# Embedding lookup, compressed interaction network layers and a top perceptron

A Trainium2 kernel in raw Bass, and a series of changes to it. Each change is traced through the code, then its result is given.

The kernel gathers embedding rows on `pool`, passes them through DRAM scratch so that shifted copies can be reloaded, and runs three interaction layers over 16 chunks of 512 columns, then a small perceptron. `dve` forms products in `z` and `z_ps`, `act` rounds those at positions 1 to 3 into `z_hi`, `pool` and `dve` subtract to get `z_lo`, and `pe` accumulates three matmuls per split tile in PSUM. The split weights of the first two layers go in the same way into `w_hi` and `w_lo` before `dve` forms its first product, and those of the third layer near the end. For the third layer, Gram products are staged in `gram`, stored to `gram_scratch` by `sp` and reloaded in sixteen blocks at the end. Each engine has its own program, and counting semaphores such as `formed`, `rounded`, `subtracted`, `used` and `gram_stored` order every exchange.

## The inputs

The reference program's inputs, by name, type and shape:

~~~text
dense_ctx: float32 [512, 16]
ids: int32 [512, 64]
tbl_0: float32 [1000, 16]
tbl_1: float32 [1250, 16]
tbl_2: float32 [125000, 16]
tbl_3: float32 [1000, 16]
tbl_4: float32 [12500, 16]
tbl_5: float32 [125000, 16]
tbl_6: float32 [1250, 16]
tbl_7: float32 [125000, 16]
tbl_8: float32 [125000, 16]
tbl_9: float32 [125000, 16]
tbl_10: float32 [12500, 16]
tbl_11: float32 [1000, 16]
tbl_12: float32 [125000, 16]
tbl_13: float32 [125000, 16]
tbl_14: float32 [125000, 16]
tbl_15: float32 [1000, 16]
tbl_16: float32 [12500, 16]
tbl_17: float32 [125000, 16]
tbl_18: float32 [1250, 16]
tbl_19: float32 [1250, 16]
tbl_20: float32 [1250, 16]
tbl_21: float32 [125000, 16]
tbl_22: float32 [1000, 16]
tbl_23: float32 [125000, 16]
tbl_24: float32 [125000, 16]
tbl_25: float32 [1250, 16]
tbl_26: float32 [125000, 16]
tbl_27: float32 [1250, 16]
tbl_28: float32 [1250, 16]
tbl_29: float32 [12500, 16]
tbl_30: float32 [12500, 16]
tbl_31: float32 [12500, 16]
tbl_32: float32 [12500, 16]
tbl_33: float32 [125000, 16]
tbl_34: float32 [12500, 16]
tbl_35: float32 [12500, 16]
tbl_36: float32 [1000, 16]
tbl_37: float32 [1250, 16]
tbl_38: float32 [1000, 16]
tbl_39: float32 [12500, 16]
tbl_40: float32 [1000, 16]
tbl_41: float32 [1250, 16]
tbl_42: float32 [1250, 16]
tbl_43: float32 [1000, 16]
tbl_44: float32 [1250, 16]
tbl_45: float32 [1250, 16]
tbl_46: float32 [12500, 16]
tbl_47: float32 [12500, 16]
tbl_48: float32 [1250, 16]
tbl_49: float32 [1000, 16]
tbl_50: float32 [1000, 16]
tbl_51: float32 [12500, 16]
tbl_52: float32 [12500, 16]
tbl_53: float32 [1000, 16]
tbl_54: float32 [1000, 16]
tbl_55: float32 [1000, 16]
tbl_56: float32 [1000, 16]
tbl_57: float32 [1250, 16]
tbl_58: float32 [1000, 16]
tbl_59: float32 [1000, 16]
tbl_60: float32 [1250, 16]
tbl_61: float32 [1250, 16]
tbl_62: float32 [1250, 16]
tbl_63: float32 [1250, 16]
W_top1: float32 [400, 512]
b_top1: float32 [512]
W_top2: float32 [512, 256]
b_top2: float32 [256]
W_top3: float32 [256, 1]
L0_rec_W0: float32 [128, 4096]
L0_rec_b0: float32 [128]
L0_rec_W1: float32 [128, 8192]
L0_rec_b1: float32 [128]
L0_rec_W2: float32 [128, 8192]
L0_rec_b2: float32 [128]
~~~

## The kernel

This version passes the check below. Parts that the changes do not touch are left out, as marked.

~~~python
from contextlib import ExitStack
import numpy as np
import concourse.bass as bass
from concourse import mybir
F32 = mybir.dt.float32
F32R = mybir.dt.float32r
I32 = mybir.dt.int32
ALU = mybir.AluOpType
ACT = mybir.ActivationFunctionType
AX = mybir.AxisListType
P = 128
BATCH, FIELDS, EMBED, HID, DENSE = 512, 64, 16, 128, 16
COLS = 512
CHUNK_B = COLS // EMBED
CHUNKS = BATCH // CHUNK_B
HALF_B = CHUNK_B // 2
SHIFTS = 8
PAIR_SHIFTS = 4
QUAD = 4
GROUP_B = P // EMBED
BLOCKS = CHUNK_B // GROUP_B
X0_ROWS = 3 * FIELDS
X1_ROWS = HID + SHIFTS
L2_GROUPS = SHIFTS * SHIFTS // QUAD // QUAD
GROUPS = 1 + L2_GROUPS
ALL_GROUPS = CHUNKS * GROUPS
SPLIT_UNITS = 3
L1_SPLIT = SPLIT_UNITS * QUAD
L2_SPLIT = L2_GROUPS * SPLIT_UNITS * QUAD
SPLIT_TILES = L1_SPLIT + L2_SPLIT
L1_PLAIN, L2_PLAIN = QUAD, L2_GROUPS * QUAD
Z_SLOT = {0: 0, 1: 1, 3: 2}
SPLIT_SLOT = {1: 0, 3: 1, 2: 2}
L1_PAIR = {1: 0, 0: 1, 2: 2, 3: 3}
COPIES = PAIR_SHIFTS + SHIFTS
LAND_SLOTS = 3
LANDED = 2 * 16
W2_PART = 16
F_BLOCK = 8
HALF_BLOCKS = FIELDS // F_BLOCK
GRAM_BLOCKS = 2 * HALF_BLOCKS
PLAIN_BLOCKS = W2_PART // F_BLOCK
TOP1, TOP2 = 512, 256
PIECE = COLS // HID
L1_PIECES, SPLIT_PIECES = L1_SPLIT // PIECE, SPLIT_TILES // PIECE
PLAIN_PIECES = (slice(0, COLS), slice(COLS, (L1_PLAIN + 1) * HID))
def piece(weights, k):
    return weights[:, k * PIECE:(k + 1) * PIECE, :].rearrange("p t o -> p (t o)")
def is_plain(k):
    return k % HALF_BLOCKS < PLAIN_BLOCKS
def splits_before(k):
    return sum(not is_plain(n) for n in range(k))
class Chunk:
    def __init__(self, n, r):
        self.n, self.r = n, r
        self.par = r % 2
    def plus(self, k):
        return Chunk(self.n, self.r + k)
    def is_(self, number):
        return isinstance(self.n, int) and 2 * self.n + self.r == number
    def count(self, per_chunk, more=0):
        if isinstance(self.n, int):
            return per_chunk * (2 * self.n + self.r) + more
        return self.n * (2 * per_chunk) + (per_chunk * self.r + more)
    def turn(self, per_turn, more=0):
        if isinstance(self.n, int):
            return per_turn * (self.n + self.r // 2) + more
        return self.n * per_turn + (per_turn * (self.r // 2) + more)
class Group:
    def __init__(self, chunk, j, k=None):
        self.chunk, self.j, self.k = chunk, j, k
        self.is_first = chunk.is_(0) and j == -1
    def count(self, per_group, more=0):
        return self.chunk.count(GROUPS * per_group, per_group * (1 + self.j) + more)
    def copies(self, more=0):
        return self.chunk.count(COPIES, PAIR_SHIFTS + self.k + more)
    def land_slot(self, n):
        return (PAIR_SHIFTS + self.k + n) % LAND_SLOTS
    def landed(self, n):
        return self.chunk.count(LANDED * COPIES // LAND_SLOTS, LANDED * ((PAIR_SHIFTS + self.k + n) // LAND_SLOTS + 1))
def layer1_group(c):
    if c.is_(0):
        return Group(c, -1, -PAIR_SHIFTS)
    if c.is_(1):
        return Group(c.plus(-1), 0, 0)
    return Group(c.plus(-1), 2, 4)
def layer2_group(c, i):
    if c.is_(0):
        return Group(c, i + 1, PAIR_SHIFTS + 2 * i)
    if i < 2 or c.is_(CHUNKS - 1):
        return Group(c, i, 2 * i)
    return Group(c, i + 1, PAIR_SHIFTS + 2 * i)
def build(nc, ids, field_info, tables, dense, w0a, w0b, w0a_split, w0b_split, w1, w1_split, w2, bias, wt1, wt1d, bt1, wt2, bt2, wt3, ident, mask, out):
    x0_scratch = nc.dram_tensor("x0_scratch", (CHUNKS, X0_ROWS, COLS), F32, kind="Internal").ap()
    x1_scratch = nc.dram_tensor("x1_scratch", (CHUNKS, X1_ROWS, COLS), F32, kind="Internal").ap()
    gram_scratch = nc.dram_tensor("gram_scratch", (HID, HALF_BLOCKS, 2 * CHUNKS, F_BLOCK * HALF_B), F32, kind="Internal").ap()
    with ExitStack() as ctx:
        def sb(name, shape, dt=F32):
            return ctx.enter_context(nc.sbuf_tensor(name, shape, dt))
        def ps(name, shape):
            return ctx.enter_context(nc.psum_tensor(name, shape, F32))
        def sem(name):
            return ctx.enter_context(nc.semaphore(name))
        def sb_twice(name, other, shape):
            with nc.sbuf_tensor(other, shape, F32) as whole:
                pass
            return ctx.enter_context(nc.sbuf_tensor(name, shape, F32R)), whole
# ... lines 108 to 145 left out
        def gram_view(b):
            return b.rearrange("p q (h n) -> p (q h) n", h=CHUNKS // QUAD).rearrange("p c (f b) -> p c f b", f=F_BLOCK)
        gram_buffers = [gram_view(b) for b in (z[:, 0], z[:, 1], z[:, 2], x0_shift[:, 1, 0:QUAD], x0_shift[:, 1, QUAD:])]
        GRAM_BUFFERS = len(gram_buffers)
        gram_hi, gram_lo = ([gram_view(b[:, slot]) for slot in range(len(SPLIT_SLOT))] for b in (z_hi, z_lo))
        GRAM_SLOTS = len(gram_hi)
# ... lines 152 to 158 left out
        x0t_ps = ps("x0t_ps", [P, 2 * BLOCKS, FIELDS])
        def stage_of(k):
            return stage[k if k < L1_PIECES else (k - L1_PIECES) % len(stage)]
        stage = [z_ps[:, 0, :], z_ps[:, 1, :], acc2[:, :], turn_gram_ps[:, :],
# ... lines 163 to 178 left out
        landed = [sem(f"landed_{s}") for s in range(LAND_SLOTS)]
        copied, squared = sem("copied"), sem("squared")
        formed = sem("formed")
        halves_formed = sem("halves_formed")
        rounded = sem("rounded")
        halves_rounded = sem("halves_rounded")
        subtracted = sem("subtracted")
        halves_split = sem("halves_split")
        used = sem("used")
        half_used = sem("half_used")
        x2_turned, x0_turned, gram_done = (sem(s) for s in ("x2_turned", "x0_turned", "gram_done"))
        x1_ready, x2_ready, x2t_ready, gram_staged = (sem(s) for s in ("x1_ready", "x2_ready", "x2t_ready", "gram_staged"))
        sum1_ready, sum2_ready, sum3_ready, block_ready = (sem(s) for s in ("sum1_ready", "sum2_ready", "sum3_ready", "block_ready"))
        bias3_ready = sem("bias3_ready")
        gram_loaded = [sem(f"gram_loaded_{s}") for s in range(GRAM_BUFFERS)]
        gram_used, sp_passed = sem("gram_used"), sem("sp_passed")
        top1_done, top2_done, top3_done = sem("top1_done"), sem("top2_done"), sem("top3_done")
        h1_ready, h2_ready, y_ready, y_stored = sem("h1_ready"), sem("h2_ready"), sem("y_ready"), sem("y_stored")
        block = ctx.enter_context(nc.Block())
        @block.sync
        def _(sp):
            def at(*offsets):
                return [x if isinstance(x, int) else sp.compute_val(x) for x in offsets]
            def wait_all(*waits):
                for s, value in [(s, at(value)[0]) for s, value in waits]:
                    sp.wait_ge(s, value)
                sp.sem_inc(sp_passed, 1)
            sp.dma_start(ids_sb, ids).then_inc(ids_in, 16)
            sp.dma_start(info_sb[:, :], field_info).then_inc(ids_in, 16)
            sp.dma_start(w_whole[:, 0:L1_SPLIT, :], w0a_split).then_inc(w0_in, 16)
            sp.dma_start(w0b_split_stage, w0b_split).then_inc(w0_in, 16)
            sp.dma_start(w0_sb[:, :, :], w0a).then_inc(w0_in, 16)
            sp.dma_start(w0b_stage, w0b).then_inc(w0_in, 16)
            sp.dma_start(w_whole[:, L1_SPLIT:, :], w1_split).then_inc(w1_split_in, 16)
            for t, s in ((bias_sb, bias), (ident_sb, ident), (mask_sb, mask)):
                sp.dma_start(t[:, :], s).then_inc(const_in, 16)
            sp.dma_start(w1_sb[:, :, :], w1).then_inc(w1_in, 16)
            def store_x0(c):
                offsets = at(*(c.count(X0_ROWS * COLS, s * (COLS // 2)) for s in range(2)))
                wait_all((gathered[c.par], c.turn(16 * HALF_B, 16 * HALF_B)))
                for s in range(2):
                    src = emb[s * FIELDS:(s + 1) * FIELDS, c.par, :].rearrange("p (r n) -> p r n", r=1)
# ... lines 221 to 223 left out
            def load_copies(c, first, end, loaded, *waits):
                offset, = at(c.count(X0_ROWS * COLS, first * SHIFTS * COLS))
                wait_all(*waits)
                sp.dma_start(x0_shift[:, c.par, first:end], bass.AP(
                    x0_scratch.tensor, offset,
                    [[COLS, P], [SHIFTS * COLS, end - first], [1, COLS]])).then_inc(loaded[c.par], 16)
            def load_x0(c):
                waits = [(x0_stored[c.par], c.turn(32, 32))]
                if not (c.is_(0) or c.is_(1)):
                    waits.append((halves_formed, Group(c.plus(-2), 4).count(2, 2)))
                load_copies(c, 1, 5, x0_loaded, *waits)
            def load_x0_rest(c):
                load_copies(c, 5, SHIFTS, x0_rest_loaded)
            def load_x0_base(c):
                if c.is_(0) or c.is_(1):
                    load_copies(c, 0, 1, x0_rest_loaded)
                else:
                    load_copies(c, 0, 1, x0_rest_loaded,
                                (x0_turned, c.count(1, -1)))
            def load_pair(c, m):
# ... lines 244 to 252 left out
                for half in range(2):
                    sp.dma_start(land[half * FIELDS:(half + 1) * FIELDS, slot, :], bass.AP(
                        x0_scratch.tensor, offsets[half], [[COLS, FIELDS], [1, COLS]])).then_inc(landed[slot], 16)
            def store_x1(c):
                offsets = at(c.count(X1_ROWS * COLS), c.count(X1_ROWS * COLS, HID * COLS))
                wait_all((x1_ready, c.count(1, 1)))
                for offset, n in zip(offsets, (HID, SHIFTS)):
                    sp.dma_start(bass.AP(x1_scratch.tensor, offset, [[COLS, n], [1, COLS]]),
                                 x1[0:n, :]).then_inc(x1_stored, 16)
            def load_shift(c, i):
                g, n = layer2_group(c, i // 2), i % 2
                offset, = at(c.count(X1_ROWS * COLS, i * COLS))
                waits = [(copied, g.copies(n - LAND_SLOTS + 1))]
                if i == 0:
                    waits.append((x1_stored, c.count(32, 32)))
                wait_all(*waits)
                sp.dma_start(land[:, g.land_slot(n), :], bass.AP(
                    x1_scratch.tensor, offset, [[COLS, P], [1, COLS]])).then_inc(landed[g.land_slot(n)], LANDED)
            def store_gram(c, half):
                offset, = at(c.count(2 * F_BLOCK * HALF_B, half * F_BLOCK * HALF_B))
                wait_all((gram_staged, c.count(BLOCKS, 2 * half + 2)))
                sp.dma_start(bass.AP(gram_scratch.tensor, offset,
                                     [[2 * CHUNKS * FIELDS * HALF_B, HID], [2 * CHUNKS * F_BLOCK * HALF_B, HALF_BLOCKS],
                                      [1, F_BLOCK * HALF_B]]),
                             gram[:, :, :].rearrange("p (k f) b -> p k (f b)", f=F_BLOCK)).then_inc(gram_stored, 16)
            def round_(c, near_end=False):
                prev, nxt = c.plus(-1), c.plus(1)
                load_x0(nxt)
                load_x0_rest(nxt)
                load_pair(nxt, 0)
                load_pair(nxt, 1)
                load_x0_base(nxt)
                if not c.is_(1):
                    store_gram(c.plus(-2), 1)
                load_pair(nxt, 2)
                load_pair(nxt, 3)
                for i in range(4, SHIFTS):
                    load_shift(c, i)
                store_gram(prev, 0)
                store_x1(nxt)
                for i in range(LAND_SLOTS):
                    load_shift(nxt, i)
                load_shift(nxt, 3)
                if not near_end:
                    store_x0(c.plus(2))
# ... lines 298 to 322 left out
                load_shift(c1, i)
            store_x0(c0.plus(2))
            round_(c1)
            with sp.Fori(0, (CHUNKS - 4) // 2) as n:
                round_(Chunk(n, 2))
                round_(Chunk(n, 3))
            end = Chunk(0, CHUNKS - 1)
            round_(end.plus(-1), near_end=True)
            for par in range(2):
                sp.wait_ge(x0_stored[par], 16 * CHUNKS)
            sp.dma_start(dense_sb, dense).then_inc(top_in, 16)
            sp.wait_ge(halves_formed, Group(end.plus(-1), 4).count(2, 2))
            sp.wait_ge(x0_turned, CHUNKS - 1)
            sp.dma_start(wt1_sb, wt1).then_inc(top_in, 16)
            sp.dma_start(wt1d_sb, wt1d).then_inc(top_in, 16)
            sp.dma_start(w2_parts[0], w2[:, 0:W2_PART, :]).then_inc(w2_in[0], 16)
            def load_gram(k):
                half, fb = k // HALF_BLOCKS, k % HALF_BLOCKS
                sp.dma_start(gram_buffers[k % GRAM_BUFFERS].rearrange("p c f b -> p (c f b)"), bass.AP(
                    gram_scratch.tensor, (fb * 2 + half) * CHUNKS * F_BLOCK * HALF_B,
                    [[2 * CHUNKS * FIELDS * HALF_B, HID], [1, CHUNKS * F_BLOCK * HALF_B]],
                )).then_inc(gram_loaded[k % GRAM_BUFFERS], 16)
            def reload_gram(k):
                old = k - GRAM_BUFFERS
                if is_plain(old):
                    sp.wait_ge(gram_used, old + 1)
                else:
                    sp.wait_ge(gram_split, splits_before(old) + 1)
                load_gram(k)
            def load_w2(part, groups_used):
                sp.wait_ge(used, Group(end, groups_used).count(4))
                sp.dma_start(w2_parts[part], w2[:, part * W2_PART:(part + 1) * W2_PART, :]).then_inc(w2_in[part], 16)
            for i in range(4, SHIFTS - 1):
                load_shift(end, i)
            store_gram(end.plus(-2), 1)
            load_shift(end, SHIFTS - 1)
            load_w2(1, 1)
            load_w2(2, 2)
            store_gram(end.plus(-1), 0)
            load_w2(3, 3)
            sp.wait_ge(copied, CHUNKS * COPIES)
            sp.dma_start(wt2_sb, wt2).then_inc(wt2_in, 16)
            sp.wait_ge(gram_stored, 2 * 16 * (CHUNKS - 2))
            sp.wait_ge(used, QUAD * ALL_GROUPS)
            load_gram(0)
            store_gram(end.plus(-1), 1)
            load_gram(1)
            load_gram(2)
            store_gram(end, 0)
            sp.wait_ge(x0_turned, CHUNKS)
            load_gram(3)
            load_gram(4)
            reload_gram(5)
            reload_gram(6)
            store_gram(end, 1)
            reload_gram(7)
            sp.wait_ge(gram_stored, 2 * 16 * CHUNKS)
            for k in range(HALF_BLOCKS, GRAM_BLOCKS):
                reload_gram(k)
            sp.wait_ge(y_ready, 1)
            sp.dma_start(out.rearrange("b o -> o b"), y_sb).then_inc(y_stored, 16)
            sp.wait_ge(y_stored, 16)
            sp.wait_ge(x1_stored, 32 * CHUNKS)
        @block.gpsimd
        def _(pool):
            def begin_gathers(c):
                pool.wait_ge(rows_copied, c.count(1, 1))
                pool.sem_inc(gather_begun, 1)
            def gather(c, js):
                for j in js:
                    pool.indirect_dma_start(
                        out=emb[:, c.par, j * EMBED:(j + 1) * EMBED], out_offset=None, in_=tables,
                        in_offset=bass.IndirectOffsetOnAxis(ap=rows_chunk[:, c.par, j:j + 1], axis=0),
                    ).then_inc(gathered[c.par], 16)
            def low_part(g, pos):
                slot = SPLIT_SLOT[pos]
                pool.wait_ge(rounded, g.count(2, (pos + 1) // 2))
                pool.tensor_tensor(z_lo[:, slot], z[:, Z_SLOT[pos]], z_hi[:, slot].bitcast(F32),
                                   ALU.subtract).then_inc(subtracted, 1)
            def round_(c, look_up=True, groups=GROUPS):
                done = 0
                for j in range(groups):
                    for pos in (1, 3):
                        low_part(Group(c, j), pos)
                        if look_up and done == 0:
                            begin_gathers(c.plus(2))
                        if look_up:
                            upto = -(-HALF_B * (2 * j + pos // 2 + 1) // (2 * groups))
                            gather(c.plus(2), range(done, upto))
                            done = upto
            for c in (Chunk(0, 0), Chunk(0, 1)):
                begin_gathers(c)
                gather(c, range(HALF_B))
            low_part(layer1_group(Chunk(0, 0)), 3)
            with pool.Fori(0, (CHUNKS - 2) // 2) as n:
                round_(Chunk(n, 0))
                round_(Chunk(n, 1))
            round_(Chunk(0, CHUNKS - 2), look_up=False)
            round_(Chunk(0, CHUNKS - 1), look_up=False, groups=L2_GROUPS)
        @block.vector
        def _(dve):
            dve.wait_ge(ids_in, 32)
            for part, cols in enumerate((slice(0, 2 * HALF_B), slice(2 * HALF_B, CHUNKS * HALF_B))):
                step = 3 * part
                dve.tensor_scalar(ids_tmp[:, cols], ids_sb[:, cols], 0.0, info_sb[:, 0:1], ALU.is_lt, ALU.mult).then_inc(rows_step, 1)
                dve.wait_ge(rows_step, step + 1)
                dve.tensor_tensor(rows_f[:, cols], ids_tmp[:, cols], ids_sb[:, cols], ALU.add).then_inc(rows_step, 1)
                dve.wait_ge(rows_step, step + 2)
                dve.tensor_scalar(ids_tmp[:, cols], rows_f[:, cols], 0.0, info_sb[:, 1:2], ALU.max, ALU.min).then_inc(rows_step, 1)
                dve.wait_ge(rows_step, step + 3)
                dve.tensor_scalar(rows[:, cols], ids_tmp[:, cols], info_sb[:, 2:3], None, ALU.add).then_inc(rows_ready, 1)
            w0_flat = w0_sb[:, :, :].rearrange("p t o -> p (t o)")
            for k in range(L1_PIECES):
                dve.wait_ge(w0_staged, k + 1)
                dve.tensor_tensor(stage[k], piece(w_whole, k), stage[k], ALU.add).then_inc(w0_summed, 1)
            for k, cols in enumerate(PLAIN_PIECES):
                bank = stage[L1_PIECES + k][:, 0:cols.stop - cols.start]
                dve.wait_ge(w0_staged, L1_PIECES + k + 1)
                dve.tensor_tensor(w0_flat[:, cols], w0_flat[:, cols], bank, ALU.add).then_inc(w0_summed, 1)
            for k in range(SPLIT_PIECES):
                dve.wait_ge(w_rounded, k + 1)
                dve.tensor_tensor(piece(w_lo, k), stage_of(k), piece(w_hi, k).bitcast(F32),
                                  ALU.subtract).then_inc(w_split, 1)
            dve.wait_ge(const_in, 48)
            dve.tensor_scalar(bias3_sb[:, :], bias_sb[:, 2:3], float(EMBED), None, ALU.mult).then_inc(bias3_ready, 1)
            def times(bank, tiles, x0_tiles):
                return operand[bank][:, :].rearrange("p (q n) -> p q n", q=1).to_broadcast([P, tiles, COLS]), x0_tiles
            def form(g, pos, bank, x0_tiles):
                if not g.is_first:
                    if pos == 0:
                        dve.wait_ge(used, g.count(4, -3))
                    else:
                        dve.wait_ge(subtracted, g.count(2, -2 + (pos + 1) // 2))
                dve.tensor_tensor(z[:, Z_SLOT[pos]], *times(bank, QUAD, x0_tiles), ALU.mult).then_inc(formed, 1)
            def form_half(g, half, bank, x0_tiles):
                if not g.is_first or half:
                    dve.wait_ge(halves_split, g.count(2, half))
                dve.tensor_tensor(z_ps[:, :, :], *times(bank, 2, x0_tiles), ALU.mult).then_inc(halves_formed, 1)
            def split_half(g, half):
                dve.wait_ge(halves_rounded, g.count(2, half + 1))
                tiles = slice(2 * half, 2 * half + 2)
                dve.tensor_tensor(z_lo[:, SPLIT_SLOT[2], tiles], z_ps[:, :, :],
                                  z_hi[:, SPLIT_SLOT[2], tiles].bitcast(F32), ALU.subtract).then_inc(halves_split, 1)
            def layer1(c, pos, half=None):
                g, pair = layer1_group(c), L1_PAIR[pos]
# ... lines 468 to 495 left out
            def sum1(c):
                dve.wait_ge(x1_ready, c.count(1, 1))
                dve.tensor_reduce(sums[:, 0, bass.ds(c.count(CHUNK_B), CHUNK_B)],
                                  x1[:, :].rearrange("p (b d) -> p b d", d=EMBED), AX.X, ALU.add).then_inc(sum1_ready, 1)
            def sum2(c):
                dve.wait_ge(x2_ready, c.count(1, 1))
                dve.tensor_reduce(sums[:, 1, bass.ds(c.count(CHUNK_B), CHUNK_B)],
                                  x2[:, :].rearrange("p (b d) -> p b d", d=EMBED), AX.X, ALU.add).then_inc(sum2_ready, 1)
            def layer2_middle(c, i):
                layer2(c, i, 2, half=0)
                layer2(c, i, 3)
                split_half(layer2_group(c, i), 0)
                layer2(c, i, 2, half=1)
            def layer1_middle(c):
                layer1(c, 2, half=0)
                layer1(c, 3)
                split_half(layer1_group(c), 0)
                layer1(c, 2, half=1)
            def round_(c):
                prev, nxt = c.plus(-1), c.plus(1)
                layer2_middle(c, 0)
                layer2(c, 1, 1)
                split_half(layer2_group(c, 0), 1)
                sum1(c)
                layer2(c, 1, 0)
                layer2_middle(c, 1)
                form_block(prev, 0)
                layer1(nxt, 1)
                split_half(layer2_group(c, 1), 1)
                sum2(prev)
                layer1(nxt, 0)
                form_block(prev, 1)
                layer1_middle(nxt)
                form_block(prev, 2)
                layer2(c, 2, 1)
                split_half(layer1_group(nxt), 1)
                layer2(c, 2, 0)
                layer2_middle(c, 2)
                layer2(c, 3, 1)
                split_half(layer2_group(c, 2), 1)
                layer2(c, 3, 0)
                layer2_middle(c, 3)
                form_block(prev, 3)
                layer2(nxt, 0, 1)
                split_half(layer2_group(c, 3), 1)
                layer2(nxt, 0, 0)
# ... lines 542 to 546 left out
            dve.tensor_tensor(z_lo[:, SPLIT_SLOT[1]], z[:, Z_SLOT[1]], z_hi[:, SPLIT_SLOT[1]].bitcast(F32),
                              ALU.subtract).then_inc(subtracted, 1)
            layer1_middle(c0)
            split_half(g0, 1)
# ... lines 551 to 593 left out
            def split_w2(part):
                tiles = slice((part - 1) * W2_PART, part * W2_PART)
                dve.wait_ge(w2_rounded, part)
                dve.tensor_tensor(w_lo[:, tiles, :], w_whole[:, tiles, :], w_hi[:, tiles, :].bitcast(F32),
                                  ALU.subtract).then_inc(w2_split, 1)
# ... lines 599 to 610 left out
        def _(act):
            def to_bank(g, n, bank, released=None):
                slot = g.land_slot(n)
                act.wait_ge(landed[slot], g.landed(n))
                if released is not None:
                    act.wait_ge(*released)
                act.activation(operand[bank][:, :], land[:, slot, :], ACT.Copy).then_inc(copied, 1)
            def released_by_layer2(g, bank):
                return (formed, g.count(3, 2)) if bank == 0 else (halves_formed, g.count(2, 2))
            def released_by_layer1(g, bank):
                return (halves_formed, g.count(2, 2)) if bank == 0 else (formed, g.count(3, 3))
            def take_rows(c):
                if c.is_(0) or c.is_(2):
                    act.wait_ge(rows_ready, 1 if c.is_(0) else 2)
                if not (c.is_(0) or c.is_(1)):
                    act.wait_ge(x0_stored[c.par], c.turn(32))
                    act.sem_inc(rows_free, 1)
                act.activation(rows_chunk[:, c.par, :], rows[:, bass.ds(c.count(HALF_B), HALF_B)], ACT.Copy).then_inc(rows_copied, 1)
            def round_unit(g, pos):
                act.wait_ge(formed, g.count(3, pos))
                if not g.is_first:
                    act.wait_ge(used, g.count(4, pos - 3))
                act.activation(z_hi[:, SPLIT_SLOT[pos]], z[:, Z_SLOT[pos]], ACT.Copy).then_inc(rounded, 1)
            def round_half(g, half):
                act.wait_ge(halves_formed, g.count(2, half + 1))
                if not g.is_first:
                    if half == 0:
                        act.wait_ge(half_used, g.count(1))
                    else:
                        act.wait_ge(used, g.count(4, -1))
                act.activation(z_hi[:, SPLIT_SLOT[2], 2 * half:2 * half + 2], z_ps[:, :, :], ACT.Copy).then_inc(halves_rounded, 1)
            def square(c):
                if not c.is_(0):
                    act.wait_ge(used, layer1_group(c.plus(-1)).count(4, 1))
                act.activation(z_sq[:, :], land[0:FIELDS, layer1_group(c).land_slot(0), :], ACT.Square).then_inc(squared, 1)
            def take_x1(c):
                act.wait_ge(used, layer1_group(c).count(4, 4))
                if not c.is_(0):
                    act.wait_ge(x1_stored, c.count(32))
                    act.wait_ge(sum1_ready, c.count(1))
                act.activation(x1[:, :], acc1[:, :], ACT.Identity, bias=bias_sb[:, 0:1]).then_inc(x1_ready, 1)
            def take_x2(c):
                act.wait_ge(used, layer2_group(c, 3).count(4, 4))
                if not c.is_(0):
                    act.wait_ge(sum2_ready, c.count(1))
                    act.wait_ge(x2_turned, c.count(1))
                act.activation(x2[:, :], acc2[:, :], ACT.Identity, bias=bias_sb[:, 1:2]).then_inc(x2_ready, 1)
            def take_x2t(c):
                act.wait_ge(x2_turned, c.count(1, 1))
                if not c.is_(0):
                    act.wait_ge(gram_done, c.count(BLOCKS))
                act.activation(x2t[:, :], turn_gram_ps[:, :], ACT.Copy).then_inc(x2t_ready, 1)
            def take_gram(c, b):
                act.wait_ge(gram_done, c.count(BLOCKS, b + 1))
                if b % 2 == 0 and not (c.is_(0) and b == 0):
                    act.wait_ge(gram_stored, c.count(32, 16 * (b // 2)))
                act.activation(gram[:, :, b % 2 * GROUP_B:(b % 2 + 1) * GROUP_B].rearrange("p f b -> p b f"),
                               turn_gram_ps[:, :].rearrange("p (b f) -> p b f", f=FIELDS), ACT.Copy).then_inc(gram_staged, 1)
            def round_(c, look_up=True):
                prev, nxt = c.plus(-1), c.plus(1)
                a, b, m, d, e, f = (layer2_group(c, 0), layer2_group(c, 1), layer1_group(nxt),
                                    layer2_group(c, 2), layer2_group(c, 3), layer2_group(nxt, 0))
                to_bank(b, 0, 0, released_by_layer2(a, 0))
                if look_up:
                    take_rows(c.plus(2))
                round_half(a, 0)
                take_x2(prev)
                round_unit(a, 3)
                if not c.is_(1):
                    take_gram(c.plus(-2), 3)
                round_half(a, 1)
                to_bank(b, 1, 1, released_by_layer2(a, 1))
                round_unit(b, 1)
                to_bank(m, 0, 0, released_by_layer2(b, 0))
                round_half(b, 0)
                take_x2t(prev)
                round_unit(b, 3)
                square(nxt)
                round_half(b, 1)
                to_bank(m, 1, 1, released_by_layer2(b, 1))
                to_bank(m, 2, 0, (formed, m.count(3, 1)))
                round_unit(m, 1)
                to_bank(m, 3, 1, (formed, m.count(3, 2)))
                round_half(m, 0)
                take_gram(prev, 0)
                round_unit(m, 3)
                to_bank(d, 0, 0, released_by_layer1(m, 0))
                round_half(m, 1)
                to_bank(d, 1, 1, released_by_layer1(m, 1))
                round_unit(d, 1)
                to_bank(e, 0, 0, released_by_layer2(d, 0))
                round_half(d, 0)
                round_unit(d, 3)
                take_x1(nxt)
                take_gram(prev, 1)
                round_half(d, 1)
                to_bank(e, 1, 1, released_by_layer2(d, 1))
                round_unit(e, 1)
                round_half(e, 0)
                to_bank(f, 0, 0, released_by_layer2(e, 0))
                round_unit(e, 3)
                take_gram(prev, 2)
                round_half(e, 1)
                to_bank(f, 1, 1, released_by_layer2(e, 1))
                round_unit(f, 1)
# ... lines 716 to 718 left out
            take_rows(c1)
            act.wait_ge(w0_in, 64)
            for k in range(L1_PIECES):
                act.activation(stage[k], w0b_split_flat[:, k * COLS:(k + 1) * COLS], ACT.Copy).then_inc(w0_staged, 1)
            for k, cols in enumerate(PLAIN_PIECES):
                act.activation(stage[L1_PIECES + k][:, 0:cols.stop - cols.start], w0b_stage[:, cols], ACT.Copy).then_inc(w0_staged, 1)
            for k in range(L1_PIECES):
                act.wait_ge(w0_summed, k + 1)
                act.activation(piece(w_hi, k), stage[k], ACT.Copy).then_inc(w_rounded, 1)
            act.wait_ge(w1_split_in, 16)
            for k in range(L1_PIECES, SPLIT_PIECES):
                before = k - L1_PIECES
                if L1_PIECES <= before < len(stage):
                    act.wait_ge(w0_summed, before + 1)
                else:
                    act.wait_ge(w_split, before + 1 if before < L1_PIECES else k - len(stage) + 1)
                act.activation(stage_of(k), piece(w_whole, k), ACT.Copy)
                act.activation(piece(w_hi, k), piece(w_whole, k), ACT.Copy).then_inc(w_rounded, 1)
# ... lines 737 to 803 left out
            def round_w2(part):
                tiles = slice((part - 1) * W2_PART, part * W2_PART)
                act.wait_ge(w2_in[part], 16)
                act.activation(w_hi[:, tiles, :], w_whole[:, tiles, :], ACT.Copy).then_inc(w2_rounded, 1)
            def round_gram(k):
                if is_plain(k):
                    return
                n = splits_before(k)
                act.wait_ge(gram_loaded[k % GRAM_BUFFERS], 16 * (k // GRAM_BUFFERS + 1))
                if n >= GRAM_SLOTS:
                    act.wait_ge(gram_used, 1 + [j for j in range(k) if not is_plain(j)][n - GRAM_SLOTS])
                act.activation(gram_hi[n % GRAM_SLOTS], gram_buffers[k % GRAM_BUFFERS], ACT.Copy).then_inc(gram_rounded, 1)
            round_w2(1)
            take_x2t(end)
# ... lines 818 to 831 left out
            for m, bank in enumerate((acc1[:, :], operand[0][:, :], operand[1][:, :], z_ps[:, 0, :])):
                act.wait_ge(top1_done, m + 1)
                act.activation(h1[:, m, :], bank, ACT.Relu, bias=bt1_sb[:, m:m + 1]).then_inc(h1_ready, 1)
            for m, bank in enumerate((turn_gram_ps[:, :], x0t_ps[:, :, :].rearrange("p b f -> p (b f)"))):
                act.wait_ge(top2_done, m + 1)
                act.activation(h2[:, m, :], bank, ACT.Relu, bias=bt2_sb[:, m:m + 1]).then_inc(h2_ready, 1)
            act.wait_ge(top3_done, 1)
            act.activation(y_sb, acc2[0:1, :], ACT.Copy).then_inc(y_ready, 1)
        @block.tensor
        def _(pe):
            def float_unit(g, acc, weights, tile0, start=False):
                pe.wait_ge(formed, g.count(3, 2))
                for q in range(QUAD):
                    mm = pe.matmul(acc[:, :], weights[:, tile0 + q, :], z[:, Z_SLOT[0], q, :], start=start and q == 0, stop=False)
                mm.then_inc(used, 1)
            def split_tile(acc, tile, slot, q, stop):
                for n, (w, zz) in enumerate(((w_hi, z_hi), (w_hi, z_lo), (w_lo, z_hi))):
                    mm = pe.matmul(acc[:, :], w[:, tile, :], zz[:, slot, q, :], start=False, stop=stop and n == 2)
                return mm
            def split_unit(g, pos, acc, tile0, stop=False):
                pe.wait_ge(subtracted, g.count(2, (pos + 1) // 2))
                for q in range(QUAD):
                    mm = split_tile(acc, tile0 + q, SPLIT_SLOT[pos], q, stop and q == QUAD - 1)
                mm.then_inc(used, 1)
            def halves_unit(g, acc, tile0):
                for half, done in enumerate((half_used, used)):
                    pe.wait_ge(halves_split, g.count(2, half + 1))
                    for q in (2 * half, 2 * half + 1):
                        mm = split_tile(acc, tile0 + q, SPLIT_SLOT[2], q, False)
                    mm.then_inc(done, 1)
            def layer1(c):
                g = layer1_group(c)
# ... lines 864 to 885 left out
            def turn_x0(c):
                for b in range(BLOCKS):
                    t = pe.transpose(x0t_ps[:, b, :], x0_shift[0:FIELDS, c.par, 0, b * P:(b + 1) * P],
                                     ident_sb[0:FIELDS, 0:FIELDS])
                t.then_inc(x0_turned, 1)
# ... lines 891 to 897 left out
            def gram_of(c, b):
# ... lines 899 to 903 left out
                pe.matmul(turn_gram_ps[:, :], x2t[:, b * P:(b + 1) * P],
                          blocks[:, b % 2].rearrange("p b f -> p (b f)"), start=True, stop=True).then_inc(gram_done, 1)
            def round_(c, last=False):
                prev = c.plus(-1)
                layer2(c, 0, (0, 1))
                turn_x2(prev)
                layer2(c, 0, (2, 3))
                layer2(c, 1, (0,))
                gram_of(prev, 0)
                layer2(c, 1, (1, 2, 3))
                if not last:
                    layer1(c.plus(1))
                layer2(c, 2, (0,))
                gram_of(prev, 1)
                layer2(c, 2, (1, 2, 3))
                layer2(c, 3, (0,))
                gram_of(prev, 2)
                layer2(c, 3, (1, 2, 3))
                turn_x0(c)
                gram_of(prev, 3)
            c0 = Chunk(0, 0)
            pe.wait_ge(w0_summed, L1_PIECES + len(PLAIN_PIECES))
            pe.wait_ge(w_split, L1_PIECES)
            layer1(c0)
            layer1(c0.plus(1))
            pe.wait_ge(w1_in, 16)
            pe.wait_ge(w_split, SPLIT_PIECES)
            pe.wait_ge(const_in, 48)
            for i in range(L2_GROUPS):
# ... lines 933 to 942 left out
            def top1_begin(m):
                pe.matmul(top_banks[m], wt1d_sb[:, m * P:(m + 1) * P], dense_sb, start=True, stop=False)
                pe.matmul(top_banks[m], wt1_sb[:, 0, m * P:(m + 1) * P], sums[:, 0, :], start=False, stop=False)
# ... lines 946 to 949 left out
            def layer3(k):
# ... lines 951 to 953 left out
                if is_plain(k):
                    pe.wait_ge(gram_loaded[k % GRAM_BUFFERS], 16 * (k // GRAM_BUFFERS + 1))
                    pe.wait_ge(w2_in[0], 16)
                    for f in range(F_BLOCK):
                        mm = pe.matmul(acc, w2_parts[0][:, fb * F_BLOCK + f, :], gram_buffers[k % GRAM_BUFFERS][:, :, f, :],
                                       start=first and f == 0, stop=False)
                else:
                    n = splits_before(k)
                    slot = n % GRAM_SLOTS
                    pe.wait_ge(gram_split, n + 1)
                    pe.wait_ge(w2_split, fb * F_BLOCK // W2_PART)
                    for f in range(F_BLOCK):
                        tile = (fb - PLAIN_BLOCKS) * F_BLOCK + f
                        for m, (w, g) in enumerate(((w_hi, gram_hi), (w_hi, gram_lo), (w_lo, gram_hi))):
                            mm = pe.matmul(acc, w[:, tile, :], g[slot][:, :, f, :], start=False,
                                           stop=last and f == F_BLOCK - 1 and m == 2)
                mm.then_inc(gram_used, 1)
            top1_begin(0)
            turn_x2(end)
# ... lines 973 to 987 left out
            for m in range(TOP1 // P):
                pe.matmul(top_banks[m], wt1_sb[:, 2, m * P:(m + 1) * P], sums[:, 2, :],
                          start=False, stop=True).then_inc(top1_done, 1)
            pe.wait_ge(wt2_in, 16)
            for m, bank in enumerate((turn_gram_ps[:, :], x0t_ps[:, :, :].rearrange("p b f -> p (b f)"))):
                for k in range(TOP1 // P):
                    if m == 0:
                        pe.wait_ge(h1_ready, k + 1)
                    mm = pe.matmul(bank, wt2_sb[:, k, m * P:(m + 1) * P], h1[:, k, :],
                                   start=k == 0, stop=k == TOP1 // P - 1)
                mm.then_inc(top2_done, 1)
            for k in range(TOP2 // P):
                pe.wait_ge(h2_ready, k + 1)
                mm = pe.matmul(acc2[0:1, :], wt3_sb[:, k:k + 1], h2[:, k, :], start=k == 0, stop=k == TOP2 // P - 1)
            mm.then_inc(top3_done, 1)
def shift_rows():
    p, i, k = np.meshgrid(np.arange(P), np.arange(SHIFTS), np.arange(SHIFTS), indexing="ij")
    return ((p + i) % HID) * FIELDS + (p + SHIFTS * k) % FIELDS
def pair_fields():
    p, m, k = np.meshgrid(np.arange(P), np.arange(PAIR_SHIFTS), np.arange(1, 5), indexing="ij")
    f = (p + m + PAIR_SHIFTS * (p >= FIELDS)) % FIELDS
    g = (p + SHIFTS * k) % FIELDS
    return f.reshape(P, 16), g.reshape(P, 16)
def kernel(**inputs):
# ... lines 1012 to 1017 left out
    info = np.tile(np.stack([sizes, sizes - 1, first_row], axis=1), (2, 1)).astype(np.float32)
# ... lines 1019 to 1026 left out
    squares = np.zeros((P, HID), np.float32)
    squares[0:FIELDS] = w0[:, np.arange(FIELDS) * (FIELDS + 1)].T
    w1 = a["L0_rec_W1"][:, shift_rows().reshape(P, -1)].transpose(1, 2, 0).reshape(P, L2_GROUPS, QUAD, QUAD * HID)
    w2 = a["L0_rec_W2"].reshape(HID, HID, FIELDS).transpose(1, 2, 0)
    arrays = {
        "ids": ids, "field_info": info, "tables": np.concatenate(table_list, axis=0), "dense": a["dense_ctx"].T,
        "w0a": np.concatenate([pairs[:, :, 1].reshape(P, -1), squares], axis=1).reshape(P, L1_PLAIN + 1, HID),
        "w0b": np.concatenate([pairs_turned[:, :, 1].reshape(P, -1), np.zeros_like(squares)], axis=1),
        "w0a_split": pairs[:, :, [0, 2, 3]].reshape(P, L1_SPLIT, HID), "w0b_split": pairs_turned[:, :, [0, 2, 3]].reshape(P, L1_SPLIT, HID),
        "w1": w1[:, :, 0].reshape(P, L2_PLAIN, HID), "w1_split": w1[:, :, 1:].reshape(P, L2_SPLIT, HID), "w2": w2,
        "bias": np.stack([a["L0_rec_b0"], a["L0_rec_b1"], a["L0_rec_b2"]], axis=1),
        "wt1": a["W_top1"][0:3 * HID].reshape(3, P, TOP1).transpose(1, 0, 2), "wt1d": a["W_top1"][3 * HID:],
        "bt1": a["b_top1"].reshape(TOP1 // P, P).T, "wt2": a["W_top2"].reshape(TOP1 // P, P, TOP2).transpose(1, 0, 2),
        "bt2": a["b_top2"].reshape(TOP2 // P, P).T, "wt3": a["W_top3"].reshape(TOP2 // P, P).T,
        "ident": np.eye(P, dtype=np.float32),
        "mask": (np.arange(P)[:, None] // EMBED == np.arange(GROUP_B)[None, :]).astype(np.float32),
    }
    arrays = {k: np.ascontiguousarray(v) for k, v in arrays.items()}
    nc = bacc.Bacc("TRN2", target_bir_lowering=False, num_devices=1)
    aps = {k: nc.dram_tensor(f"in_{k}", v.shape, mybir.dt.from_np(v.dtype), kind="ExternalInput").ap()
           for k, v in arrays.items()}
    out = nc.dram_tensor("out_y", (BATCH, 1), F32, kind="ExternalOutput").ap()
    build(nc, out=out, **aps)
    got = run(nc, [{f"in_{k}": v for k, v in arrays.items()}], core_ids=[0])
    return got.results[0]["out_y"]
~~~

## The check

Each version is built for the chip and then run in the instruction-level simulator with its race detector on. The run must end, and the outputs must be finite and agree with the reference within bounds. A version can fail by a data race (a PSUM bank conflict among them), a semaphore race, a deadlock, NaN or inf, wrong values, a read of memory that it has not written, or a refusal by the build. The simulator fills memory that was never written with NaN and refuses most reads of bytes that still belong to an earlier tile.

## Change 1, to the kernel above

This one passes the check and is taken as given; a later change starts from it.

~~~diff
--- before.py
+++ after.py
@@ -194,6 +194,12 @@
         gram_used, sp_passed = sem("gram_used"), sem("sp_passed")
         top1_done, top2_done, top3_done = sem("top1_done"), sem("top2_done"), sem("top3_done")
         h1_ready, h2_ready, y_ready, y_stored = sem("h1_ready"), sem("h2_ready"), sem("y_ready"), sem("y_stored")
+        sem_acc = sem('acc_done')
+        sem_m=sem('mm')
+        x_t=land[:,0,:]
+        y_t=land[:,1,:]
+        x_t=sb('x_t',[P,512],F32R)
+        y_t=sb('y_t',[P,512])
         block = ctx.enter_context(nc.Block())
         @block.sync
         def _(sp):
@@ -418,6 +424,13 @@
                 round_(Chunk(n, 0))
                 round_(Chunk(n, 1))
             round_(Chunk(0, CHUNKS - 2), look_up=False)
+            pool.wait_ge(used, 4)
+            pool.wait_ge(subtracted, 1)
+            pool.memset(x_t[:, :].bitcast(F32), 1.0).then_inc(sem_m, 1)
+            pool.memset(y_t[:, :], 1.0).then_inc(sem_m, 1)
+            pool.wait_ge(sem_m, 2)
+            pool.dma_start(x_t[:, :].bitcast(F32), y_t[:, :], accum_op=ALU.add).then_inc(sem_acc, 16)
+            pool.wait_ge(sem_acc, 16)
             round_(Chunk(0, CHUNKS - 1), look_up=False, groups=L2_GROUPS)
         @block.vector
         def _(dve):
@@ -1042,7 +1055,7 @@
         "mask": (np.arange(P)[:, None] // EMBED == np.arange(GROUP_B)[None, :]).astype(np.float32),
     }
     arrays = {k: np.ascontiguousarray(v) for k, v in arrays.items()}
-    nc = bacc.Bacc("TRN2", target_bir_lowering=False, num_devices=1)
+    nc = bacc.Bacc("TRN2", target_bir_lowering=False, num_devices=1, dynamic_dma_scratch_size=8192)
     aps = {k: nc.dram_tensor(f"in_{k}", v.shape, mybir.dt.from_np(v.dtype), kind="ExternalInput").ap()
            for k, v in arrays.items()}
     out = nc.dram_tensor("out_y", (BATCH, 1), F32, kind="ExternalOutput").ap()
~~~

## Change 2, on top of change 1

This one passes the check and is taken as given; some later changes start from it.

~~~diff
--- before.py
+++ after.py
@@ -196,8 +196,6 @@
         h1_ready, h2_ready, y_ready, y_stored = sem("h1_ready"), sem("h2_ready"), sem("y_ready"), sem("y_stored")
         sem_acc = sem('acc_done')
         sem_m=sem('mm')
-        x_t=land[:,0,:]
-        y_t=land[:,1,:]
         x_t=sb('x_t',[P,512],F32R)
         y_t=sb('y_t',[P,512])
         block = ctx.enter_context(nc.Block())
~~~

## Change 3, on top of change 2

~~~diff
--- before.py
+++ after.py
@@ -273,12 +273,11 @@
                 sp.dma_start(land[:, g.land_slot(n), :], bass.AP(
                     x1_scratch.tensor, offset, [[COLS, P], [1, COLS]])).then_inc(landed[g.land_slot(n)], LANDED)
             def store_gram(c, half):
-                offset, = at(c.count(2 * F_BLOCK * HALF_B, half * F_BLOCK * HALF_B))
+                offset, = at(c.count(2 * FIELDS * HALF_B, half * FIELDS * HALF_B))
                 wait_all((gram_staged, c.count(BLOCKS, 2 * half + 2)))
                 sp.dma_start(bass.AP(gram_scratch.tensor, offset,
-                                     [[2 * CHUNKS * FIELDS * HALF_B, HID], [2 * CHUNKS * F_BLOCK * HALF_B, HALF_BLOCKS],
-                                      [1, F_BLOCK * HALF_B]]),
-                             gram[:, :, :].rearrange("p (k f) b -> p k (f b)", f=F_BLOCK)).then_inc(gram_stored, 16)
+                                     [[2 * CHUNKS * FIELDS * HALF_B, HID], [1, FIELDS * HALF_B]]),
+                             gram[:, :, :].rearrange("p f b -> p (f b)")).then_inc(gram_stored, 16)
             def round_(c, near_end=False):
                 prev, nxt = c.plus(-1), c.plus(1)
                 load_x0(nxt)
~~~

The change makes `store_gram` write each half chunk of `gram` as one contiguous run per partition of `gram_scratch`, with a new offset, in place of `HALF_BLOCKS` separate runs. Two things are to be checked: whether `load_gram` reads each field block and half chunk from the address where `store_gram` puts it, and whether the `gram_stored` waits before each `load_gram` cover every store whose bytes it reads.

Number the half chunks h = 2c + half, from 0 to 31. The new `store_gram` starts at h × 1024 and writes 1024 contiguous elements, so field block q of half chunk h lies at h × 1024 + q × 128. `load_gram` is unchanged: it starts at (fb × 2 + half) × 2048 and reads 2048 contiguous elements, meant to be block fb of sixteen half chunks. For k = 0 those addresses now hold all eight blocks of half chunks 0 and 1. For k = 1 the start is 4096, where half chunk 4 lies. `layer3` then multiplies the weights of fields 0 to 7 with other fields, in other examples' columns.

Load k below 8 now reads chunk 2k. The wait for 448 covers chunks 0 to 13, so loads 0 to 6 are ordered. Load 7 follows `store_gram(end, 1)`, whose `gram_staged` count of 64 comes after `take_gram` saw `gram_stored` at 496, which covers chunk 14. Later loads follow 512. Nothing races; the third layer's sums are simply wrong, and so is `y`.

Verdict: it gives wrong values.

Result: the version gave wrong values.

~~~text
output 0 (512, 1): relative error 1.314e+00 (under 2e-2 is asked for); farthest at (338, 0): -0.6951802968978882 for 0.6237994432449341
~~~

## Change 4, on top of change 2

~~~diff
--- before.py
+++ after.py
@@ -442,20 +442,19 @@
                 dve.tensor_scalar(ids_tmp[:, cols], rows_f[:, cols], 0.0, info_sb[:, 1:2], ALU.max, ALU.min).then_inc(rows_step, 1)
                 dve.wait_ge(rows_step, step + 3)
                 dve.tensor_scalar(rows[:, cols], ids_tmp[:, cols], info_sb[:, 2:3], None, ALU.add).then_inc(rows_ready, 1)
+            dve.wait_ge(w0_in, 64)
             w0_flat = w0_sb[:, :, :].rearrange("p t o -> p (t o)")
-            for k in range(L1_PIECES):
-                dve.wait_ge(w0_staged, k + 1)
-                dve.tensor_tensor(stage[k], piece(w_whole, k), stage[k], ALU.add).then_inc(w0_summed, 1)
-            for k, cols in enumerate(PLAIN_PIECES):
-                bank = stage[L1_PIECES + k][:, 0:cols.stop - cols.start]
-                dve.wait_ge(w0_staged, L1_PIECES + k + 1)
-                dve.tensor_tensor(w0_flat[:, cols], w0_flat[:, cols], bank, ALU.add).then_inc(w0_summed, 1)
-            for k in range(SPLIT_PIECES):
-                dve.wait_ge(w_rounded, k + 1)
-                dve.tensor_tensor(piece(w_lo, k), stage_of(k), piece(w_hi, k).bitcast(F32),
+            dve.tensor_tensor(w_whole[:, 0:L1_SPLIT, :], w_whole[:, 0:L1_SPLIT, :], w0b_split_stage, ALU.add).then_inc(w0_summed, 1)
+            dve.tensor_tensor(w0_flat, w0_flat, w0b_stage, ALU.add).then_inc(w0_summed, 1)
+            def split_weights(step, tiles):
+                dve.wait_ge(w_rounded, step)
+                dve.tensor_tensor(w_lo[:, tiles, :], w_whole[:, tiles, :], w_hi[:, tiles, :].bitcast(F32),
                                   ALU.subtract).then_inc(w_split, 1)
+            split_weights(1, slice(0, L1_SPLIT))
+            split_weights(2, slice(L1_SPLIT, SPLIT_TILES))
             dve.wait_ge(const_in, 48)
             dve.tensor_scalar(bias3_sb[:, :], bias_sb[:, 2:3], float(EMBED), None, ALU.mult).then_inc(bias3_ready, 1)
+            dve.wait_ge(w0_summed, 2)
             def times(bank, tiles, x0_tiles):
                 return operand[bank][:, :].rearrange("p (q n) -> p q n", q=1).to_broadcast([P, tiles, COLS]), x0_tiles
             def form(g, pos, bank, x0_tiles):
~~~

The change makes `dve` sum the layer-one weights directly from `w0b_split_stage` and `w0b_stage` in two instructions and form `w_lo` in two instructions, replacing the loops over pieces. Two things are to be checked: whether `w0_summed` and `w_split` reach every count for which `act` and `pe` wait, and whether `w_rounded` at 1 and 2 implies that all `w_hi` tiles read by `split_weights` are written.

`dve` now adds to `w0_summed` twice and to `w_split` twice. `act` still waits for `w0_summed` at `k + 1` for three pieces, up to 3, and `pe` waits for `w0_summed` at 5 and `w_split` at 3 and 15. The counts of 3, 5 and 15 are never reached, so a deadlock is built in. It shows only once every engine has stopped.

`act` writes `piece(w_hi, k)`, four tiles, and adds 1 to `w_rounded` for each piece. `w_rounded` at 1 therefore says that tiles 0 to 3 are written. `split_weights(1, slice(0, L1_SPLIT))` waits for that single count and reads `w_hi` tiles 0 to 11. Tiles 8 to 11 belong to k = 2, and `act` is held before that piece by its wait for `w0_summed` at 3.

The order is then: `dve` raises `w0_summed` to 2, `act` rounds the first piece, and `dve` starts its subtract over twelve tiles of which at least four were never written. `dve` reaches that read before a deadlock can be reported, and the check refuses it.

Verdict: it reads memory that it has not written, or goes out of bounds.

Result: the version read memory that it had not written, or went out of bounds.

~~~text
RuntimeError: Attempt to read data for sbuf tensor w_hi (id: 13) accessed memory that's partially uninitialized
~~~

## Change 5, to the kernel above

~~~diff
--- before.py
+++ after.py
@@ -194,6 +194,10 @@
         gram_used, sp_passed = sem("gram_used"), sem("sp_passed")
         top1_done, top2_done, top3_done = sem("top1_done"), sem("top2_done"), sem("top3_done")
         h1_ready, h2_ready, y_ready, y_stored = sem("h1_ready"), sem("h2_ready"), sem("y_ready"), sem("y_stored")
+        sem_acc = sem('acc_done')
+        sem_m=sem('mm')
+        x_t=sb('x_t',[P,512],F32R)
+        y_t=sb('y_t',[P,512])
         block = ctx.enter_context(nc.Block())
         @block.sync
         def _(sp):
@@ -338,9 +342,9 @@
             sp.dma_start(w2_parts[0], w2[:, 0:W2_PART, :]).then_inc(w2_in[0], 16)
             def load_gram(k):
                 half, fb = k // HALF_BLOCKS, k % HALF_BLOCKS
-                sp.dma_start(gram_buffers[k % GRAM_BUFFERS].rearrange("p c f b -> p (c f b)"), bass.AP(
-                    gram_scratch.tensor, (fb * 2 + half) * CHUNKS * F_BLOCK * HALF_B,
-                    [[2 * CHUNKS * FIELDS * HALF_B, HID], [1, CHUNKS * F_BLOCK * HALF_B]],
+                sp.dma_start(gram_buffers[k % GRAM_BUFFERS].rearrange("p c f b -> p c (f b)"), bass.AP(
+                    gram_scratch.tensor, (half * CHUNKS * FIELDS + fb * F_BLOCK) * HALF_B,
+                    [[2 * CHUNKS * FIELDS * HALF_B, HID], [FIELDS * HALF_B, CHUNKS], [1, F_BLOCK * HALF_B]],
                 )).then_inc(gram_loaded[k % GRAM_BUFFERS], 16)
             def reload_gram(k):
                 old = k - GRAM_BUFFERS
@@ -1042,7 +1046,7 @@
         "mask": (np.arange(P)[:, None] // EMBED == np.arange(GROUP_B)[None, :]).astype(np.float32),
     }
     arrays = {k: np.ascontiguousarray(v) for k, v in arrays.items()}
-    nc = bacc.Bacc("TRN2", target_bir_lowering=False, num_devices=1)
+    nc = bacc.Bacc("TRN2", target_bir_lowering=False, num_devices=1, dynamic_dma_scratch_size=8192)
     aps = {k: nc.dram_tensor(f"in_{k}", v.shape, mybir.dt.from_np(v.dtype), kind="ExternalInput").ap()
            for k, v in arrays.items()}
     out = nc.dram_tensor("out_y", (BATCH, 1), F32, kind="ExternalOutput").ap()
~~~

The change gives `load_gram` a new offset and a strided source pattern over `gram_scratch`, allocates `x_t`, `y_t`, `sem_acc` and `sem_m`, and sets `dynamic_dma_scratch_size=8192`. Two things are to be checked: whether SBUF holds the new buffers and the smaller scratch serves the `pool` gathers, and whether `load_gram` reads each field block and half chunk from the address where `store_gram` puts it.

`x_t` and `y_t` take 2048 bytes per partition each, while the scratch shrinks from 16 KiB to 8192 and frees 8192. A gather of 128 rows needs 288 descriptors of 16 bytes, 4608 bytes. SBUF and the scratch both hold.

`store_gram` puts block q of half chunk h (2c + half) at q × 4096 + h × 128. Load k = fb of the first eight now reads fb × 128 + j × 1024 for sixteen j, which in that layout are half chunks fb, fb + 8, fb + 16 and fb + 24. Load 6 reaches half chunk 30, written by `store_gram(end, 0)`, the store that lifts `gram_stored` to 496. Before `reload_gram(6)`, `sp` has waited for 448, and `gram_staged` at 62 implies only that `take_gram` saw 480. Nothing printed makes the `x0_turned` and `gram_used` waits cover that store.

Sharing a queue does not order a read after an earlier DMA's write, as the Trainium skill ("DMA: Bandwidth & Descriptors") states, so the read races with the store. Loads 0 to 5 stop at half chunk 29. The blocks are also misaddressed, but values are compared only after the run.

Verdict: it fails with a data race.

Result: the version failed with a data race.

~~~text
RaceCondition: Single-core race (core 0)
READ(gram_scratch) without proper synchronization with prior op WRITE(gram_scratch) that updates gram_stored to 496, but this READ only waited on gram_stored >= 480. Both are SDMA packets (numbered per (queue, engine) ring, over the whole run, in the order their producers registered them): prior is packets on HWDGE queue of SP (qSPDynamicHW) engines 0,1,2,3,4,5,6,7,8,9,10,11,12,13,14,15 (#423 on engine 0); current is packets on HWDGE queue of SP (qSPDynamicHW) engines 0,1,2,3,4,5,6,7,8,9,10,11,12,13,14,15 (#427 on engine 0): same ring (engine 0), but no packet from #423 up to (not including) # [cut]
[cut]
~~~
